# A change to a kernel

A Trainium2 kernel in Tile for eight cores. Each change is traced through the code before it is run; then its result is given, and at the end why.

## The kernel

This version passes the check below. Lines that stand in the diff are not repeated here, as marked.

~~~python
import numpy as np
from concourse import mybir, bass
F32 = mybir.dt.float32
BF16 = mybir.dt.bfloat16
I32 = mybir.dt.int32
ACT = mybir.ActivationFunctionType
ALU = mybir.AluOpType
AX = mybir.AxisListType
T = 500
TP = 512
# ... lines 11 to 17 stand in the diff
    win = 0.54 - 0.46 * np.cos(2.0 * np.pi * n / 99.0)
    k = np.arange(51)
    ang = 2.0 * np.pi * np.outer(n, k) / 100.0
    c = np.zeros((128, NCONST), np.float64)
    c[:100, 0:51] = np.cos(ang) * win[:, None]
    c[:100, 51:102] = -np.sin(ang) * win[:, None]
    c[:, 102:230] = np.eye(128)
    c[:, 230:358] = (np.arange(128)[None, :] >= np.arange(128)[:, None])
    bm = np.zeros((96, 6, 17))
    for h in range(6):
        bm[h * 16:(h + 1) * 16, h, :] = 1.0
# ... lines 29 to 48 stand in the diff
    out = outs[0]
    cb, cf = _consts()
# ... lines 51 to 79 stand in the diff
            nc.gpsimd.dma_start(out=lT[:, :, 41], in_=ins["L0_attn_ln_b"][:].rearrange("(k p) -> p k", p=96))
        wqkv = cp.tile([96, 2, 576], BF16, name="wqkv")
# ... lines 82 to 99 stand in the diff
        wua = cp.tile([128, 8 * 576], BF16, name="wua")
        wda = cp.tile([96, 8 * 768], BF16, name="wda")
        for hf in range(2):
            e0 = hf * 4
            nc.sync.dma_start(out=wga[:, e0 * 576:(e0 + 4) * 576].rearrange("p (e f) -> p e f", e=4),
                              in_=ins["L0_ffn_Wg"][e0:e0 + 4, :, :].rearrange("e (p o) d -> p e (o d)", p=128))
            nc.sync.dma_start(out=wua[:, e0 * 576:(e0 + 4) * 576].rearrange("p (e f) -> p e f", e=4),
                              in_=ins["L0_ffn_Wu"][e0:e0 + 4, :, :].rearrange("e (p o) d -> p e (o d)", p=128))
            for k in range(2):
                nc.sync.dma_start(
                    out=wda[:, e0 * 768:(e0 + 4) * 768].rearrange("p (e k f) -> p e k f", e=4, k=2)[:, :, k, :],
                    in_=ins["L0_ffn_Wd"][e0:e0 + 4, k * 96:(k + 1) * 96, :].rearrange("e p f -> p e f"))
        ident = cst[:, 102:230]
# ... lines 113 to 162 stand in the diff
        st = cp.tile([128, 16], F32, name="st")
        nc.vector.reduce_sum(st[:41, 0:1], Mu[:41, :], axis=AX.X)
# ... lines 165 to 236 stand in the diff
                for k in range(2):
                    for fo in range(3):
# ... lines 239 to 311 stand in the diff
            nc.vector.reciprocal(den[:W, :], den[:W, :])
            at = wp.tile([128, 12, 16], BF16, name="at")
            nc.vector.tensor_tensor(at[:W, :, :], nv[:, :, 0:16], den[:W, :, None].broadcast_to([W, 12, 16]), op=ALU.mult)
# ... lines 315 to 326 stand in the diff
                for k in range(2):
                    nc.tensor.matmul(o, lhsT=win(attnT[:, k, :], hf, jj), rhs=wpr[:, k, :], start=False, stop=False, skip_group_check=True)
            fP.append(P_)
            bs = wp.tile([W, 2, 6], F32, name="bs")
            mv = wp.tile([W, 2, 2], F32, name="mv")
            for jj in range(2):
                nc.vector.bn_stats(bs[:, jj, :], P_[:W, jj * 192:(jj + 1) * 192])
            for jj in range(2):
                nc.vector.bn_aggr(mv[:, jj, :], bs[:, jj, :])
            ve = wp.tile([W, 2], F32, name="ve")
            nc.vector.tensor_scalar(ve[:], mv[:, :, 1], 1e-5, None, op0=ALU.add)
            rs = wp.tile([W, 2], F32, name="rs")
            nc.gpsimd.tensor_tensor(rs[:], ve[:], cfs[:W, 5:7], op=ALU.pow)
            xt = wp.tile([W, 2, 192], BF16, name="xt")
            for jj in range(2):
                nc.vector.tensor_scalar(xt[:, jj, :], P_[:W, jj * 192:(jj + 1) * 192], mv[:, jj, 0:1], rs[:, jj:jj + 1],
                                        op0=ALU.subtract, op1=ALU.mult)
            xP = bank(BF16)
            for k in range(2):
                for jj in range(2):
                    nc.tensor.transpose(xP[:96, k * 256 + jj * 128:k * 256 + jj * 128 + W], xt[:, jj, k * 96:(k + 1) * 96], ident[:W, :W])
# ... lines 348 to 353 stand in the diff
                    nc.tensor.matmul(lgP[:W, jj * 8:jj * 8 + 8], lhsT=x_[:, k, jj, :], rhs=wrT[:, k, :], start=(k == 0), stop=(k == 1))
            lg = lgP[:W, :16].rearrange("p (j e) -> p j e", j=2)
            nmx = wp.tile([W, 2], F32, name="nmx")
            nc.vector.tensor_reduce(nmx[:], lg, axis=AX.X, op=ALU.max, negate=True)
            ex = wp.tile([W, 2, 8], F32, name="ex")
            sm = wp.tile([W, 2], F32, name="sm")
            sel = wp.tile([W, 2, 8], F32, name="sel")
            top = wp.tile([W, 2, 8], F32, name="top")
            cm = wp.tile([W, 2, 8], F32, name="cm")
            sc = wp.tile([W, 2], F32, name="sc")
            for jj in range(2):
                nc.scalar.activation(ex[:, jj, :], lg[:, jj, :], ACT.Exp, bias=nmx[:, jj:jj + 1], accum_out=sm[:, jj:jj + 1])
            for jj in range(2):
                nc.vector.scalar_tensor_tensor(sel[:, jj, :], ebias[:W, :], sm[:, jj:jj + 1], ex[:, jj, :], op0=ALU.mult, op1=ALU.add)
# ... lines 368 to 417 stand in the diff
                                     start=(fo == 0), stop=(fo == 2))
# ... lines 419 to 433 stand in the diff
                (recv,) = cc.sems
                cc.remote_dma_broadcast_einops(every[hf][:], o16[hf][:].rearrange("p j d -> p (j d)"), remote_sem=recv,
                                               repeat="R p f -> S p R f")
# ... lines 437 to 444 stand in the diff
~~~

## The check

Each version is built for the chip and then run in the instruction-level simulator with its race detector on. The run must end, and the outputs must be finite and agree with the reference within bounds. A version can fail by a data race, a semaphore race, a deadlock, NaN or inf, wrong values, a read of memory that it has not written, or a refusal by the build. The simulator fills memory that was never written with NaN and refuses most reads of bytes that still belong to an earlier tile. Tile gives a tile its slot at its first write; tiles of one tag take their slots in the order in which the code first writes them, while other ready work may be reordered; a deadlock over slots is found when the kernel is built.

## Change 1, to the kernel above

~~~diff
--- before.py
+++ after.py
@@ -11,7 +11,7 @@
 W = 125
 def input_shard_spec():
     return {"x": (("core_a", "core_b", "hbm"), None)}
-NCONST = 640
+NCONST = 1024
 def _consts():
     import ml_dtypes
     n = np.arange(100)
@@ -29,20 +29,23 @@
     c[:96, 358:460] = bm.reshape(96, 102)
     c[:, 462:470] = np.arange(8)[None, :]
     c[:, 470:598] = 1.0
-    c[:, 598 + 41] = 1.0
+    c[0, 598 + 41] = 1.0
+    c[1, 598 + 42] = 1.0
+    c[1, 641:833] = 1.0
     f = np.zeros((128, 8), np.float32)
     f[:, 0] = 1e-6
-    f[[40, 41, 104, 105], 0] = np.e
+    f[[40, 41, 42, 104, 105, 106], 0] = np.e
     f[:64, 1] = (1.0 + 1e-5) / 192
     f[64:, 1] = 1.0 / 192
     f[:64, 2] = 1e-10
     f[64:, 2] = 1e-5
-    f[[41, 105], 1] = 0.0
-    f[[41, 105], 2] = 1.0
+    f[[41, 42, 105, 106], 1] = 0.0
+    f[[41, 42, 105, 106], 2] = 1.0
     par = (np.arange(128) // 16) % 2
     f[:, 3] = par == 0
     f[:, 4] = par == 1
     f[:, 5:7] = -0.5
+    f[:, 7] = -1.0
     return c.astype(ml_dtypes.bfloat16), f
 def kernel(tc, ins, outs):
     nc = tc.nc
@@ -51,29 +54,34 @@
     cdram = nc.inline_tensor(cb, name="kconst")
     fdram = nc.inline_tensor(cf, name="kconstf")
     with tc.sbuf_pool(name="cst", bufs=1) as cp, tc.sbuf_pool(name="wk", bufs=2) as wp, \
-            tc.psum_pool(name="psm", bufs=5) as pm_, tc.psum_pool(name="psf", bufs=2) as pf_, \
-            tc.psum_pool(name="psk", bufs=1) as pk_:
-        def bank(dt=F32, pool=pm_):
-            return pool.tile([128, 512 if dt == F32 else 1024], dt, name="bank")
+            tc.psum_pool(name="psc", bufs=3) as psc, tc.psum_pool(name="psm", bufs=3) as psm, \
+            tc.psum_pool(name="psf", bufs=2) as psf:
+        def bank(dt=F32, pool=None):
+            return (pool or psm).tile([128, 512 if dt == F32 else 1024], dt, name="bank")
         def row(ap):
             return ap.rearrange("(o d) -> o d", o=1)
-        xs = cp.tile([125, 4, 160], BF16, name="xs")
-        nc.sync.dma_start(out=xs[:], in_=ins["x"][:, :].flatten().rearrange("(p j s) -> p j s", p=125, j=4))
+        nc.scalar.preload_act_table_set("natural_log_exp_and_others")
+        xs = cp.tile([125, 4, 100], BF16, name="xs")
+        nc.sync.dma_start(out=xs[:], in_=ins["x"][:, :].flatten().rearrange("(j p s) -> p j s", p=125, j=4)[:, :, 0:100])
         cst = cp.tile([128, NCONST], BF16, name="cst")
         nc.scalar.dma_start(out=cst[:], in_=cdram[:, :])
+        dct = cp.tile([13, 40], BF16, name="dct")
+        nc.sync.dma_start(out=dct[:], in_=ins["L0_tok_dct"][:, :])
+        wpj = cp.tile([13, 192], BF16, name="wpj")
+        nc.scalar.dma_start(out=wpj[:], in_=ins["L0_tok_w_proj"][:, :])
         mel4 = cp.tile([40, 2, 51], BF16, name="mel4")
         nc.sync.dma_start(out=mel4[:], in_=ins["L0_tok_mel_filters"][:, None, :].broadcast_to([40, 2, 51]))
         cfs = cp.tile([128, 8], F32, name="cfs")
         nc.scalar.dma_start(out=cfs[:], in_=fdram[:, :])
-        dct = cp.tile([13, 40], BF16, name="dct")
-        nc.gpsimd.dma_start(out=dct[:], in_=ins["L0_tok_dct"][:, :])
-        wpj = cp.tile([13, 192], BF16, name="wpj")
-        nc.sync.dma_start(out=wpj[:], in_=ins["L0_tok_w_proj"][:, :])
         Mu = cp.tile([42, 192], BF16, name="Mu")
         nc.gpsimd.dma_start(out=Mu[40:41, :], in_=row(ins["L0_tok_b_proj"][:]))
         nc.gpsimd.dma_start(out=Mu[41:42, :], in_=row(ins["L0_attn_b_proj"][:]))
-        brow = cp.tile([1, 768], BF16, name="brow")
-        lT = cp.tile([96, 2, 42], BF16, name="lT")
+        brow = cp.tile([2, 768], BF16, name="brow")
+        lT = cp.tile([96, 2, 43], BF16, name="lT")
+        lG = cp.tile([96, 2, 43], BF16, name="lG")
+        nc.vector.memset(lT[:], 0.0)
+        nc.vector.memset(lG[:], 0.0)
+        nc.vector.memset(brow[:], 0.0)
         gcol = cp.tile([96, 2], BF16, name="gcol")
         with nc.allow_non_contiguous_dma("two short columns"):
             nc.gpsimd.dma_start(out=gcol[:], in_=ins["L0_attn_ln_g"][:].rearrange("(k p) -> p k", p=96))
@@ -82,18 +90,19 @@
         nc.sync.dma_start(out=wqkv[:], in_=ins["L0_attn_W_qkv"][:, :].rearrange("(k p) d -> p k d", p=96))
         wgt = cp.tile([96, 2, 192], BF16, name="wgt")
         nc.sync.dma_start(out=wgt[:], in_=ins["L0_attn_W_gate"][:, :].rearrange("(k p) d -> p k d", p=96))
-        nc.gpsimd.dma_start(out=brow[:, 0:576], in_=row(ins["L0_attn_b_qkv"][:]))
-        nc.gpsimd.dma_start(out=brow[:, 576:768], in_=row(ins["L0_attn_b_gate"][:]))
+        nc.gpsimd.dma_start(out=brow[0:1, 0:576], in_=row(ins["L0_attn_b_qkv"][:]))
+        nc.gpsimd.dma_start(out=brow[0:1, 576:768], in_=row(ins["L0_attn_b_gate"][:]))
+        nc.gpsimd.dma_start(out=brow[1:2, 0:192], in_=cdram[1:2, 641:833])
         sgs = cp.tile([128, 576], BF16, name="sgs")
         nc.sync.dma_start(out=sgs[:], in_=ins["L0_ffn_sg"][:, :].rearrange("(p o) d -> p (o d)", p=128))
         sus = cp.tile([128, 576], BF16, name="sus")
         nc.sync.dma_start(out=sus[:], in_=ins["L0_ffn_su"][:, :].rearrange("(p o) d -> p (o d)", p=128))
         sds = cp.tile([96, 2, 384], BF16, name="sds")
         nc.sync.dma_start(out=sds[:], in_=ins["L0_ffn_sd"][:, :].rearrange("(k p) f -> p k f", p=96))
+        wr = cp.tile([8, 192], BF16, name="wr")
+        nc.sync.dma_start(out=wr[:], in_=ins["L0_ffn_w_router"][:, :])
         wpr = cp.tile([96, 2, 192], BF16, name="wpr")
         nc.sync.dma_start(out=wpr[:], in_=ins["L0_attn_W_proj"][:, :].rearrange("(k p) d -> p k d", p=96))
-        wr = cp.tile([8, 192], BF16, name="wr")
-        nc.sync.dma_start(out=wr[:], in_=ins["L0_ffn_w_router"][:, :])
         ebias = cp.tile([128, 8], BF16, name="ebias")
         nc.sync.dma_start(out=ebias[:], in_=row(ins["L0_ffn_expert_bias"][:]).broadcast_to([128, 8]))
         wga = cp.tile([128, 8 * 576], BF16, name="wga")
@@ -113,50 +122,53 @@
         tri = cst[:, 230:358]
         bmask = cst[:96, 358:460]
         ones = cst[:, 470:598]
-        onehot41 = cst[0:1, 598:640]
+        rowsel = cst[0:2, 598:641]
         melT = cp.tile([102, 128], BF16, name="melT")
         nc.vector.memset(melT[:], 0.0)
-        lG = cp.tile([96, 2, 42], BF16, name="lG")
-        nc.gpsimd.memset(lG[:], 0.0)
         logE = cp.tile([128, TP], BF16, name="logE")
+        L2 = cp.tile([128, TP], BF16, name="L2")
         kf = cp.tile([96, 2, TP], BF16, name="kf")
         qf = cp.tile([96, 2, TP], BF16, name="qf")
         q2 = cp.tile([96, 2, 2, TP], BF16, name="q2")
         attnT = cp.tile([96, 2, TP], BF16, name="attnT")
-        nc.gpsimd.memset(logE[:, T:TP], 0.0)
+        def pads(t3):
+            return t3.rearrange("p (h q) -> p h q", h=2)[:, :, 250:256]
+        nc.gpsimd.memset(pads(logE[:]), 0.0)
+        nc.gpsimd.memset(pads(L2[:]), 0.0)
+        vx = cp.tile([128, 4, 12, 17], BF16, name="vx")
+        nc.gpsimd.memset(vx[:, 0:2, :, :], 1.0)
         for t in range(2):
-            nc.gpsimd.memset(kf[:, t, T:TP], 0.0)
-            nc.gpsimd.memset(qf[:, t, T:TP], 0.0)
-            nc.gpsimd.memset(attnT[:, t, T:TP], 0.0)
+            nc.gpsimd.memset(pads(kf[:, t, :]), 0.0)
+            nc.gpsimd.memset(pads(qf[:, t, :]), 0.0)
+            nc.gpsimd.memset(pads(attnT[:, t, :]), 0.0)
             for par in range(2):
-                nc.gpsimd.memset(q2[:, t, par, T:TP], 0.0)
-        vx = [cp.tile([128, 12, 17], BF16, name=f"vx{c}") for c in range(4)]
-        for c in range(4):
-            nc.gpsimd.memset(vx[c][:], 1.0)
+                nc.gpsimd.memset(pads(q2[:, t, par, :]), 0.0)
+        nc.gpsimd.memset(vx[:, 2:4, :, :], 1.0)
         o16 = [cp.tile([128, 2, 192], BF16, name=f"o16{h}") for h in range(2)]
         for h in range(2):
-            nc.gpsimd.memset(o16[h][:], 0.0)
-        dmy = cp.tile([1, 2], F32, name="dmy")
-        nc.vector.memset(dmy[:], 1.0)
-        nc.scalar.activation(dmy[:, 1:2], dmy[:, 0:1], ACT.Ln)
-        pf = bank(BF16)
-        for j in range(4):
-            nc.tensor.transpose(pf[:100, j * 128:j * 128 + 125], xs[:, j, 0:100], ident[:125, :125])
+            nc.gpsimd.memset(o16[h][96:128], 0.0)
+        H = 250
+        def two(ap):
+            return ap.rearrange("p (t q) -> p t q", t=2)
         fr = cp.tile([100, T], BF16, name="fr")
-        pfv = pf[:100, :512].rearrange("s (j p) -> s j p", j=4)[:, :, :125]
-        frv = fr[:, :].rearrange("s (p j) -> s j p", j=4)
-        nc.vector.tensor_copy(frv[:, 0:2, :], pfv[:, 0:2, :])
-        nc.scalar.copy(frv[:, 2:4, :], pfv[:, 2:4, :])
-        pd = bank()
-        nc.tensor.matmul(pd[:102, :T], lhsT=cst[:100, 0:102], rhs=fr[:], start=True, stop=True)
         pw = cp.tile([102, T], BF16, name="pw")
-        nc.scalar.activation(pw[:], pd[:102, :T], ACT.Square)
+        def front_a(h):
+            pf = bank(BF16)
+            for j in range(2):
+                nc.tensor.transpose(pf[:100, j * 128:j * 128 + W], xs[:, 2 * h + j, :], ident[:W, :W])
+            nc.vector.tensor_copy(two(fr[:, h * H:h * H + H]), two(pf[:100, :256])[:, :, :W])
+            pd = bank(pool=psc)
+            nc.tensor.matmul(pd[:102, :H], lhsT=cst[:100, 0:102], rhs=fr[:, h * H:h * H + H], start=True, stop=True)
+            nc.scalar.activation(pw[:, h * H:h * H + H], pd[:102, :H], ACT.Square)
+        def front_b(h):
+            pe = bank(pool=psc)
+            nc.tensor.matmul(pe[:, :H], lhsT=melT[:], rhs=pw[:, h * H:h * H + H], start=True, stop=True)
+            nc.scalar.activation(logE[:, h * 256:h * 256 + H], pe[:, :H], ACT.Ln, bias=cfs[:, 0:1])
+        front_a(0)
+        front_a(1)
         pt = bank(BF16)
         nc.tensor.transpose(pt[:102, :40], mel4[:, :, :].rearrange("p a b -> p (a b)"), ident[:40, :40])
         nc.vector.tensor_copy(melT[:, :].rearrange("p (a c) -> p a c", a=2)[:, :, 0:40], pt[:102, None, :40].broadcast_to([102, 2, 40]))
-        pe = bank()
-        nc.tensor.matmul(pe[:, :T], lhsT=melT[:], rhs=pw[:], start=True, stop=True)
-        nc.scalar.activation(logE[:, :T], pe[:, :T], ACT.Ln, bias=cfs[:, 0:1])
         pm = bank()
         nc.tensor.matmul(pm[:40, :192], lhsT=dct[:], rhs=wpj[:], start=True, stop=True)
         nc.vector.tensor_copy(Mu[:40, :], pm[:40, :192])
@@ -165,72 +177,45 @@
         nc.vector.tensor_scalar(st[:41, 1:2], st[:41, 0:1], 1.0 / 192, None, op0=ALU.mult)
         Mc = cp.tile([41, 192], BF16, name="Mc")
         nc.vector.tensor_scalar(Mc[:], Mu[:41, :], st[:41, 1:2], None, op0=ALU.subtract)
-        sq = cp.tile([96, 2, T], BF16, name="sq")
-        for t in range(2):
-            hcP = bank(pool=pf_)
-            nc.tensor.matmul(hcP[:96, :T], lhsT=Mc[:, t * 96:(t + 1) * 96], rhs=logE[:41, :T], start=True, stop=True)
-            nc.scalar.activation(sq[:, t, :], hcP[:96, :T], ACT.Square)
-        varP = bank(pool=pk_)
-        for t in range(2):
-            nc.tensor.matmul(varP[:, :T], lhsT=ones[:96, :], rhs=sq[:, t, :], start=(t == 0), stop=(t == 1))
-        SR = cp.tile([128, T], F32, name="SR")
-        nc.scalar.activation(SR[:], varP[:, :T], ACT.Ln, bias=cfs[:, 2:3], scale=cfs[:, 1:2])
-        nc.scalar.activation(SR[:], SR[:], ACT.Exp, scale=-0.5)
-        L2 = cp.tile([128, TP], BF16, name="L2")
-        nc.gpsimd.memset(L2[:, T:TP], 0.0)
-        nc.vector.tensor_tensor(L2[:, :T], logE[:, :T], SR[:], op=ALU.mult)
+        front_b(0)
+        front_b(1)
+        sq = cp.tile([96, 2, TP], BF16, name="sq")
+        SR = cp.tile([128, TP], F32, name="SR")
+        for h in range(2):
+            hs_ = slice(h * 256, h * 256 + H)
+            hcP = bank(pool=psc)
+            for t in range(2):
+                nc.tensor.matmul(hcP[:96, t * 256:t * 256 + H], lhsT=Mc[:, t * 96:(t + 1) * 96], rhs=logE[:41, hs_], start=True, stop=True)
+            nc.scalar.activation(sq[:, :, hs_], two(hcP[:96, :])[:, :, :H], ACT.Square)
+            varP = bank(pool=psc)
+            for t in range(2):
+                nc.tensor.matmul(varP[:, :H], lhsT=ones[:96, :], rhs=sq[:, t, hs_], start=(t == 0), stop=(t == 1))
+            nc.scalar.activation(SR[:, hs_], varP[:, :H], ACT.Ln, bias=cfs[:, 2:3], scale=cfs[:, 1:2])
+            nc.scalar.activation(SR[:, hs_], SR[:, hs_], ACT.Exp, scale=-0.5)
+            nc.vector.tensor_tensor(L2[:, hs_], logE[:, hs_], SR[:, hs_], op=ALU.mult)
         pmt = bank(BF16)
         for k in range(2):
             nc.tensor.transpose(pmt[:96, k * 64:k * 64 + 41], Mc[:, k * 96:(k + 1) * 96], ident[:41, :41])
-        nc.vector.tensor_copy(lG[:, :, 0:41], pmt[:96, :128].rearrange("p (k m) -> p k m", k=2)[:, :, 0:41])
+        nc.vector.tensor_copy(lG[:, :, 0:41], two(pmt[:96, :128])[:, :, 0:41])
         for k in range(2):
             nc.vector.tensor_scalar(lT[:, k, 0:41], lG[:, k, 0:41], gcol[:, k:k + 1], None, op0=ALU.mult)
-        MW = cp.tile([106, 768], BF16, name="MW")
+        MW = cp.tile([107, 768], BF16, name="MW")
+        wC = bank()
+        for k in range(2):
+            nc.tensor.matmul(wC[64:107, :192], lhsT=lG[:, k, :], rhs=wgt[:, k, :], start=(k == 0), stop=False)
+        nc.tensor.matmul(wC[64:107, :192], lhsT=rowsel, rhs=brow[:, 576:768], start=False, stop=True)
+        nc.vector.tensor_copy(MW[64:107, 576:768], wC[64:107, :192])
         wA = bank()
         for k in range(2):
-            nc.tensor.matmul(wA[:42, :384], lhsT=lT[:, k, :], rhs=wqkv[:, k, 0:384], start=(k == 0), stop=False)
-        nc.tensor.matmul(wA[:42, :384], lhsT=onehot41, rhs=brow[:, 0:384], start=False, stop=True)
-        nc.scalar.copy(MW[:42, 0:384], wA[:42, :384])
+            nc.tensor.matmul(wA[:43, :384], lhsT=lT[:, k, :], rhs=wqkv[:, k, 0:384], start=(k == 0), stop=False)
+        nc.tensor.matmul(wA[:43, :384], lhsT=rowsel, rhs=brow[:, 0:384], start=False, stop=True)
+        nc.vector.tensor_copy(MW[:43, 0:384], wA[:43, :384])
         wB = bank()
         for k in range(2):
-            nc.tensor.matmul(wB[:42, :192], lhsT=lT[:, k, :], rhs=wqkv[:, k, 384:576], start=(k == 0), stop=False)
-        nc.tensor.matmul(wB[:42, :192], lhsT=onehot41, rhs=brow[:, 384:576], start=False, stop=True)
-        nc.vector.tensor_copy(MW[:42, 384:576], wB[:42, :192])
-        wC = bank()
-        for k in range(2):
-            nc.tensor.matmul(wC[64:106, :192], lhsT=lG[:, k, :], rhs=wgt[:, k, :], start=(k == 0), stop=False)
-        nc.tensor.matmul(wC[64:106, :192], lhsT=onehot41, rhs=brow[:, 576:768], start=False, stop=True)
-        nc.vector.tensor_copy(MW[64:106, 576:768], wC[64:106, :192])
-        th = cp.tile([96, 2, T], BF16, name="th")
-        for t in range(2):
-            zP = bank()
-            nc.tensor.matmul(zP[:96, :T], lhsT=MW[64:106, 576 + t * 96:576 + (t + 1) * 96], rhs=L2[64:106, :T], start=True, stop=True)
-            nc.scalar.activation(th[:, t, :], zP[:96, :T], ACT.Tanh, scale=0.5)
-        for t in range(2):
-            kP = bank()
-            nc.tensor.matmul(kP[:96, :T], lhsT=MW[:42, 192 + t * 96:192 + (t + 1) * 96], rhs=L2[:42, :T], start=True, stop=True)
-            kk = wp.tile([96, T], BF16, name="kk")
-            nc.vector.scalar_tensor_tensor(kk[:], th[:, t, :], 1.0, kP[:96, :T], op0=ALU.add, op1=ALU.mult)
-            ek = wp.tile([96, T], BF16, name="ek")
-            nc.scalar.activation(ek[:], kk[:], ACT.Exp, scale=0.5)
-            rk = wp.tile([96, T], BF16, name="rk")
-            nc.vector.tensor_scalar(rk[:], kk[:], 0.0, 0.5, op0=ALU.max, op1=ALU.mult)
-            nc.vector.scalar_tensor_tensor(kf[:, t, :T], ek[:], 1.0, rk[:], op0=ALU.min, op1=ALU.add)
-        for t in range(2):
-            qP = bank()
-            nc.tensor.matmul(qP[:96, :T], lhsT=MW[:42, t * 96:(t + 1) * 96], rhs=L2[:42, :T], start=True, stop=True)
-            eq = wp.tile([96, T], BF16, name="eq")
-            nc.scalar.activation(eq[:], qP[:96, :T], ACT.Exp)
-            rq = wp.tile([96, T], BF16, name="rq")
-            nc.scalar.activation(rq[:], qP[:96, :T], ACT.Relu)
-            nc.vector.scalar_tensor_tensor(qf[:, t, :T], eq[:], 1.0, rq[:], op0=ALU.min, op1=ALU.add)
-            for par in range(2):
-                nc.vector.tensor_scalar(q2[:, t, par, :T], qf[:, t, :T], cfs[:96, 3 + par:4 + par], None, op0=ALU.mult)
-        for c in range(4):
-            vP = bank()
-            nc.tensor.matmul(vP[:, :192], lhsT=L2[:42, c * W:c * W + 128], rhs=MW[:42, 384:576], start=True, stop=True)
-            nc.scalar.copy(vx[c][:W, :, 0:16], vP[:W, :192].rearrange("p (h d) -> p h d", h=12))
-        def expert_weights(g_ap, u_ap, d_ap):
+            nc.tensor.matmul(wB[:43, :192], lhsT=lT[:, k, :], rhs=wqkv[:, k, 384:576], start=(k == 0), stop=False)
+        nc.tensor.matmul(wB[:43, :192], lhsT=rowsel, rhs=brow[:, 384:576], start=False, stop=True)
+        nc.vector.tensor_copy(MW[:43, 384:576], wB[:43, :192])
+        def expert_weights(g_ap, u_ap, d_ap, dscale=None):
             res = []
             for nm, ap in (("wgT", g_ap), ("wuT", u_ap)):
                 tp = bank(BF16)
@@ -239,73 +224,108 @@
                         nc.tensor.transpose(tp[:96, (k * 3 + fo) * 128:(k * 3 + fo + 1) * 128], ap(fo, k), ident)
                 w = wp.tile([96, 2, 384], BF16, name=nm, bufs=3)
                 eng = nc.vector.tensor_copy if nm == "wgT" else nc.scalar.copy
-                eng(w[:], tp[:96, :768].rearrange("p (k f) -> p k f", k=2))
+                eng(w[:], two(tp[:96, :768]))
                 res.append(w)
             tp = bank(BF16)
             for fo in range(3):
                 for k in range(2):
                     nc.tensor.transpose(tp[:, fo * 192 + k * 96:fo * 192 + k * 96 + 96], d_ap(k, fo), ident[:96, :96])
             w = wp.tile([128, 3, 192], BF16, name="wdT", bufs=3)
-            nc.vector.tensor_copy(w[:], tp[:, :576].rearrange("p (o d) -> p o d", o=3))
+            src = tp[:, :576].rearrange("p (o d) -> p o d", o=3)
+            if dscale is None:
+                nc.vector.tensor_copy(w[:], src)
+            else:
+                nc.vector.tensor_scalar(w[:], src, dscale, None, op0=ALU.mult)
             res.append(w)
             return res
         wS = expert_weights(lambda fo, k: sgs[:, fo * 192 + k * 96:fo * 192 + k * 96 + 96],
                             lambda fo, k: sus[:, fo * 192 + k * 96:fo * 192 + k * 96 + 96],
-                            lambda k, fo: sds[:, k, :].rearrange("p (f o) -> p f o", o=3)[:, :, fo])
+                            lambda k, fo: sds[:, k, :].rearrange("p (f o) -> p f o", o=3)[:, :, fo], dscale=0.5)
         pr = bank(BF16)
         for k in range(2):
             nc.tensor.transpose(pr[:96, k * 8:k * 8 + 8], wr[:, k * 96:k * 96 + 96], ident[:8, :8])
         wrT = cp.tile([96, 2, 8], BF16, name="wrT")
-        nc.vector.tensor_copy(wrT[:], pr[:96, :16].rearrange("p (k e) -> p k e", k=2))
-        kvP = bank(pool=pk_)
-        S = None
-        for c in range(4):
-            c0 = c * W
-            A = []
+        nc.vector.tensor_copy(wrT[:], two(pr[:96, :16]))
+        th = cp.tile([96, 2, TP], BF16, name="th")
+        def qkv(h):
+            hs_ = slice(h * 256, h * 256 + H)
+            zP = bank(pool=psc)
+            for t in range(2):
+                nc.tensor.matmul(zP[:96, t * 256:t * 256 + H], lhsT=MW[64:107, 576 + t * 96:576 + (t + 1) * 96], rhs=L2[64:107, hs_], start=True, stop=True)
+            nc.scalar.activation(th[:, :, hs_], two(zP[:96, :])[:, :, :H], ACT.Tanh, scale=0.5)
+            kP = bank(pool=psc)
+            for t in range(2):
+                nc.tensor.matmul(kP[:96, t * 256:t * 256 + H], lhsT=MW[:43, 192 + t * 96:192 + (t + 1) * 96], rhs=L2[:43, hs_], start=True, stop=True)
+            kk = wp.tile([96, 2, H], BF16, name="kk")
+            nc.vector.scalar_tensor_tensor(kk[:], th[:, :, hs_], 1.0, two(kP[:96, :])[:, :, :H], op0=ALU.add, op1=ALU.mult)
+            ek = wp.tile([96, 2, H], BF16, name="ek")
+            nc.scalar.activation(ek[:], kk[:], ACT.Exp, scale=0.5)
+            qP = bank(pool=psc)
+            for t in range(2):
+                nc.tensor.matmul(qP[:96, t * 256:t * 256 + H], lhsT=MW[:43, t * 96:(t + 1) * 96], rhs=L2[:43, hs_], start=True, stop=True)
+            eq = wp.tile([96, 2, H], BF16, name="eq")
+            nc.scalar.activation(eq[:], two(qP[:96, :])[:, :, :H], ACT.Exp, bias=cfs[:96, 7:8])
+            nc.vector.scalar_tensor_tensor(qf[:, :, hs_], eq[:], 1.0, two(qP[:96, :])[:, :, :H], op0=ALU.min, op1=ALU.max)
+            for par in range(2):
+                nc.vector.tensor_scalar(q2[:, :, par, hs_], qf[:, :, hs_], cfs[:96, 3 + par:4 + par], None, op0=ALU.mult)
+            rk = wp.tile([96, 2, H], BF16, name="rk")
+            nc.vector.tensor_scalar(rk[:], kk[:], 0.0, 0.5, op0=ALU.max, op1=ALU.mult)
+            nc.vector.scalar_tensor_tensor(kf[:, :, hs_], ek[:], 1.0, rk[:], op0=ALU.min, op1=ALU.add)
+            vP = bank()
+            for j in range(2):
+                c = 2 * h + j
+                nc.tensor.matmul(vP[:, j * 192:j * 192 + 192], lhsT=L2[:43, h * 256 + j * W:h * 256 + j * W + 128], rhs=MW[:43, 384:576], start=True, stop=True)
+            nc.scalar.copy(vx[:W, 2 * h:2 * h + 2, :, 0:16], vP[:W, :384].rearrange("p (j h d) -> p j h d", j=2, h=12))
+        kvP = bank(pool=psf)
+        A, S = {}, {}
+        def scores(c):
+            c0 = 256 * (c // 2) + W * (c % 2)
             for r in range(3):
-                sP = bank()
+                sP = bank(pool=psc)
                 for t in range(2):
                     nc.tensor.matmul(sP[:, t * 256:t * 256 + 256].rearrange("p (a q) -> p a q", a=2),
                                      lhsT=kf[32 * r:32 * r + 32, t, c0:c0 + 128],
                                      rhs=q2[32 * r:32 * r + 32, t, :, c0:c0 + 128], start=True, stop=True)
                 a = wp.tile([128, 4, 128], BF16, name=f"A{r}")
                 sv = sP[:, :].rearrange("p (a q) -> p a q", a=4)
-                if r == 0:
+                if r == 2:
                     nc.vector.tensor_tensor(a[:], sv, tri[:, None, :].broadcast_to([128, 4, 128]), op=ALU.mult)
                 else:
                     nc.scalar.copy(a[:], sv)
                     nc.gpsimd.affine_select(a[:], a[:], pattern=[[0, 4], [1, 128]], compare_op=ALU.is_ge,
                                             fill=0.0, base=0, channel_multiplier=-1)
-                A.append(a)
+                A[c, r] = a
+        def state(c):
+            c0 = 256 * (c // 2) + W * (c % 2)
+            ktP = bank(BF16)
+            for t in range(2):
+                nc.tensor.transpose(ktP[:W, t * 96:t * 96 + 96], kf[:, t, c0:c0 + W], ident[:96, :96])
+            kt = wp.tile([128, 192], BF16, name="kt")
+            nc.scalar.copy(kt[:W, :], ktP[:W, :192])
+            for t in range(2):
+                nc.tensor.matmul(kvP[:96, t * 102:t * 102 + 102], lhsT=kt[:W, t * 96:t * 96 + 96],
+                                 rhs=vx[:W, c, 6 * t:6 * t + 6, :].rearrange("p h d -> p (h d)"),
+                                 start=(c == 0 and t == 0), stop=(c == 2), skip_group_check=True)
+            S[c] = wp.tile([96, 2, 102], BF16, name="S")
+            nc.vector.tensor_tensor(S[c][:], two(kvP[:96, :204]), bmask[:, None, :].broadcast_to([96, 2, 102]), op=ALU.mult)
+        def av(c):
+            c0 = 256 * (c // 2) + W * (c % 2)
             nP = bank()
             first = True
             if c > 0:
                 for t in range(2):
-                    nc.tensor.matmul(nP[:, t * 102:t * 102 + 102], lhsT=qf[:, t, c0:c0 + 128], rhs=S[:, t, :],
+                    nc.tensor.matmul(nP[:, t * 102:t * 102 + 102], lhsT=qf[:, t, c0:c0 + 128], rhs=S[c - 1][:, t, :],
                                      start=first, stop=False, skip_group_check=True)
                     first = False
             n = 0
-            for r in range(3):
+            for r in (2, 0, 1):
                 for t in range(2):
                     for par in range(2):
-                        h = 6 * t + 2 * r + par
+                        hd = 6 * t + 2 * r + par
                         n += 1
-                        nc.tensor.matmul(nP[:, h * 17:h * 17 + 17], lhsT=A[r][:W, 2 * t + par, :], rhs=vx[c][:W, h, :],
+                        nc.tensor.matmul(nP[:, hd * 17:hd * 17 + 17], lhsT=A[c, r][:W, 2 * t + par, :], rhs=vx[:W, c, hd, :],
                                          start=first, stop=(n == 12), skip_group_check=True)
                         first = False
-            if c < 3:
-                ktP = bank(BF16)
-                for t in range(2):
-                    nc.tensor.transpose(ktP[:W, t * 96:t * 96 + 96], kf[:, t, c0:c0 + W], ident[:96, :96])
-                kt = wp.tile([128, 192], BF16, name="kt")
-                nc.scalar.copy(kt[:W, :], ktP[:W, :192])
-                for t in range(2):
-                    nc.tensor.matmul(kvP[:96, t * 102:t * 102 + 102], lhsT=kt[:W, t * 96:t * 96 + 96],
-                                     rhs=vx[c][:W, 6 * t:6 * t + 6, :].rearrange("p h d -> p (h d)"),
-                                     start=(c == 0 and t == 0), stop=(c == 2), skip_group_check=True)
-                S = wp.tile([96, 2, 102], BF16, name="S")
-                nc.vector.tensor_tensor(S[:], kvP[:96, :204].rearrange("p (t f) -> p t f", t=2),
-                                        bmask[:, None, :].broadcast_to([96, 2, 102]), op=ALU.mult)
             nv = nP[:W, :204].rearrange("p (h d) -> p h d", h=12)
             den = wp.tile([128, 12], F32, name="den")
             nc.vector.tensor_scalar(den[:W, :], nv[:, :, 16], 1e-6, None, op0=ALU.add)
@@ -315,12 +335,15 @@
             atP = bank(BF16)
             for t in range(2):
                 nc.tensor.transpose(atP[:96, t * 128:t * 128 + W], at[:W, 6 * t:6 * t + 6, :].rearrange("p h d -> p (h d)"), ident[:W, :W])
-            nc.vector.tensor_copy(attnT[:, :, c0:c0 + W], atP[:96, :256].rearrange("p (t q) -> p t q", t=2)[:, :, :W])
+            nc.scalar.copy(attnT[:, :, c0:c0 + W], two(atP[:96, :256])[:, :, :W])
         def win(ap, hf, jj):
-            return ap[:, 250 * hf:250 * hf + 256].rearrange("p (q j) -> p q j", j=2)[:, :, jj]
+            return ap[:, 256 * hf:256 * hf + 256].rearrange("p (q j) -> p q j", j=2)[:, :, jj]
         fP, xf, cmb, cact = [], [], [], []
-        for hf in range(2):
-            P_ = bank(pool=pf_)
+        key = cp.tile([1, 8], F32, name="key")
+        ks = cp.tile([1, 8], F32, name="ks")
+        eid = cp.tile([1, 8], I32, name="eid")
+        def post(hf):
+            P_ = bank(pool=psf)
             for jj in range(2):
                 o = P_[:, jj * 192:(jj + 1) * 192]
                 nc.tensor.matmul(o, lhsT=win(logE[:42, :], hf, jj), rhs=Mu[:], start=(jj == 0), stop=False, skip_group_check=True)
@@ -348,6 +371,8 @@
             x_ = cp.tile([96, 2, 2, W], BF16, name=f"xf{hf}")
             nc.vector.tensor_copy(x_[:], xP[:96, :512].rearrange("p (k j q) -> p k j q", k=2, j=2)[:, :, :, :W])
             xf.append(x_)
+        def route(hf):
+            x_ = xf[hf]
             lgP = bank()
             for jj in range(2):
                 for k in range(2):
@@ -368,50 +393,56 @@
                 nc.vector.max(top[:, jj, :], sel[:, jj, :])
                 nc.vector.scalar_tensor_tensor(cm[:, jj, :], sel[:, jj, :], top[:, jj, 1:2], ex[:, jj, :], op0=ALU.is_ge, op1=ALU.mult,
                                                accum_out=sc[:, jj:jj + 1])
-            ac = wp.tile([W, 2, 8], BF16, name="ac")
+            ac = cp.tile([W, 2, 8], BF16, name=f"ac{hf}")
             nc.vector.tensor_scalar(ac[:], cm[:], 0.0, None, op0=ALU.is_gt)
             cact.append(ac)
+            if hf == 0:
+                ctP = bank()
+                for jj in range(2):
+                    nc.tensor.matmul(ctP[:1, :8], lhsT=ones[:W, 0:1], rhs=ac[:, jj, :], start=(jj == 0), stop=(jj == 1))
+                nc.vector.scalar_tensor_tensor(key[:], ctP[:1, :8], 8.0, cst[0:1, 462:470], op0=ALU.mult, op1=ALU.add)
+                nc.vector.max(ks[:], key[:])
+                nc.vector.tensor_copy(eid[:], ks[:])
+                nc.vector.tensor_scalar(eid[:], eid[:], 7, None, op0=ALU.bitwise_and)
             rd = wp.tile([W, 2], F32, name="rd")
             nc.vector.scalar_tensor_tensor(rd[:], sm[:], 1e-9, sc[:], op0=ALU.mult, op1=ALU.add)
             nc.vector.reciprocal(rd[:], rd[:])
             cb_ = cp.tile([W, 2, 8], F32, name=f"cmb{hf}")
             nc.vector.tensor_tensor(cb_[:], cm[:], rd[:, :, None].broadcast_to([W, 2, 8]), op=ALU.mult)
             cmb.append(cb_)
-            if hf == 0:
-                ctP = bank()
-                for jj in range(2):
-                    nc.tensor.matmul(ctP[:1, :8], lhsT=ones[:W, 0:1], rhs=ac[:, jj, :], start=(jj == 0), stop=(jj == 1))
-                key = cp.tile([1, 8], F32, name="key")
-                nc.vector.scalar_tensor_tensor(key[:], ctP[:1, :8], 8.0, cst[0:1, 462:470], op0=ALU.mult, op1=ALU.add)
-                ks = cp.tile([1, 8], F32, name="ks")
-                nc.vector.max(ks[:], key[:])
-                eid = cp.tile([1, 8], I32, name="eid")
-                nc.vector.tensor_copy(eid[:], ks[:])
-                nc.vector.tensor_scalar(eid[:], eid[:], 7, None, op0=ALU.bitwise_and)
-        def ffn_h(hf, w):
+        def ffn_h(hf, w, form="silu"):
             hs = wp.tile([128, 3, 250], BF16, name="hs", bufs=3)
             x_ = xf[hf]
             for fo in range(3):
-                P_ = bank()
+                P_ = bank(pool=psc)
                 for i in range(2):
                     for k in range(2):
                         nc.tensor.matmul(P_[:, i * 256:i * 256 + 250], lhsT=w[i][:, k, fo * 128:(fo + 1) * 128],
                                          rhs=x_[:, k, :, :].rearrange("p j q -> p (j q)"), start=(k == 0), stop=(k == 1))
                 sg = wp.tile([128, 250], BF16, name="sg", bufs=3)
-                nc.scalar.activation(sg[:], P_[:, 0:250], ACT.Silu)
-                nc.vector.tensor_tensor(hs[:, fo, :], sg[:], P_[:, 256:506], op=ALU.mult)
+                if form == "tanh":
+                    nc.scalar.activation(sg[:], P_[:, 0:250], ACT.Tanh, scale=0.5)
+                    t1 = wp.tile([128, 250], BF16, name="t1", bufs=2)
+                    nc.vector.scalar_tensor_tensor(t1[:], sg[:], 1.0, P_[:, 0:250], op0=ALU.add, op1=ALU.mult)
+                    nc.vector.tensor_tensor(hs[:, fo, :], t1[:], P_[:, 256:506], op=ALU.mult)
+                else:
+                    nc.scalar.activation(sg[:], P_[:, 0:250], ACT.Silu)
+                    if form == "twice":
+                        nc.vector.scalar_tensor_tensor(hs[:, fo, :], sg[:], 2.0, P_[:, 256:506], op0=ALU.mult, op1=ALU.mult)
+                    else:
+                        nc.vector.tensor_tensor(hs[:, fo, :], sg[:], P_[:, 256:506], op=ALU.mult)
             return hs
         acc = [cp.tile([128, 2, 192], F32, name=f"acc{h}") for h in range(2)]
         def shared(hf):
-            hs = ffn_h(hf, wS)
+            hs = ffn_h(hf, wS, "tanh" if hf == 0 else "twice")
             for jj in range(2):
                 for fo in range(3):
                     nc.tensor.matmul(fP[hf][:W, jj * 192:(jj + 1) * 192], lhsT=hs[:, fo, jj * W:jj * W + W], rhs=wS[2][:, fo, :],
                                      start=False, stop=(jj == 1 and fo == 2), skip_group_check=True)
-            nc.scalar.copy(acc[hf][:W, :, :], fP[hf][:W, :384].rearrange("p (j d) -> p j d", j=2))
+            nc.scalar.copy(acc[hf][:W, :, :], two(fP[hf][:W, :384]))
         def routed(hf, w, e, dst):
             hs = ffn_h(hf, w)
-            yP = bank(pool=pk_)
+            yP = bank()
             for jj in range(2):
                 for fo in range(3):
                     nc.tensor.matmul(yP[:W, jj * 192:(jj + 1) * 192], lhsT=hs[:, fo, jj * W:jj * W + W], rhs=w[2][:, fo, :],
@@ -419,15 +450,10 @@
             for jj in range(2):
                 nc.vector.scalar_tensor_tensor(dst[:W, jj, :], yP[:W, jj * 192:(jj + 1) * 192],
                                                cmb[hf][:, jj, bass.ds(e, 1)], acc[hf][:W, jj, :], op0=ALU.mult, op1=ALU.add)
-        shared(0)
-        wE, es = [], []
-        for i in range(2):
-            e = nc.values_load(eid[0:1, i:i + 1], engines=[mybir.EngineType.PE, mybir.EngineType.DVE], min_val=0, max_val=7)
-            es.append(e)
-            wE.append(expert_weights(lambda fo, k: wga[:, bass.ds(e * 576 + fo * 192 + k * 96, 96)],
-                                     lambda fo, k: wua[:, bass.ds(e * 576 + fo * 192 + k * 96, 96)],
-                                     lambda k, fo: wda[:, bass.ds(e * 768 + k * 384 + fo, 128, 3)]))
-            routed(0, wE[i], e, acc[0] if i == 0 else o16[0])
+        def routed_weights(e):
+            return expert_weights(lambda fo, k: wga[:, bass.ds(e * 576 + fo * 192 + k * 96, 96)],
+                                  lambda fo, k: wua[:, bass.ds(e * 576 + fo * 192 + k * 96, 96)],
+                                  lambda k, fo: wda[:, bass.ds(e * 768 + k * 384 + fo, 128, 3)])
         every = [cp.tile([128, 8, 384], BF16, name=f"every{h}") for h in range(2)]
         def send(hf):
             with tc.collective(replica_groups=[list(range(8))], shared_outs=[every[hf][:]], sems=1) as cc:
@@ -437,8 +463,56 @@
                 cc.wait_inc(recv, 16, acquire=[every[hf][:]])
             ov = out[:, 250 * hf:250 * hf + 250, :].rearrange("r (p j) d -> p r (j d)", j=2)
             nc.sync.dma_start(out=ov, in_=every[hf][:W, :, :])
+        qkv(0)
+        scores(0)
+        state(0)
+        qkv(1)
+        scores(1)
+        av(0)
+        state(1)
+        scores(2)
+        av(1)
+        state(2)
+        post(0)
+        scores(3)
+        av(2)
+        route(0)
+        av(3)
+        shared(0)
+        PEe, DVEe = mybir.EngineType.PE, mybir.EngineType.DVE
+        es = [nc.values_load(eid[0:1, i:i + 1], engines=[PEe, DVEe], min_val=0, max_val=7) for i in range(2)]
+        post(1)
+        route(1)
+        wE = [routed_weights(es[0])]
+        shared(1)
+        ct2 = bank()
+        for hf in range(2):
+            for jj in range(2):
+                nc.tensor.matmul(ct2[:1, :8], lhsT=ones[:W, 0:1], rhs=cact[hf][:, jj, :], start=(hf + jj == 0), stop=(hf + jj == 2))
+        xa = cp.tile([1, 8], F32, name="xa")
+        xm = cp.tile([1, 8], F32, name="xm")
+        xn = cp.tile([1, 1], F32, name="xn")
+        xk = cp.tile([1, 8], F32, name="xk")
+        xo = cp.tile([1, 8], F32, name="xo")
+        xi = cp.tile([1, 9], I32, name="xi")
+        nc.vector.tensor_scalar(xa[:], ct2[:1, :8], 0.5, None, op0=ALU.is_gt)
+        nc.vector.scalar_tensor_tensor(xm[:], key[:], ks[:, 1:2], xa[:], op0=ALU.is_lt, op1=ALU.mult, accum_out=xn[:])
+        nc.vector.scalar_tensor_tensor(xk[:], xm[:], 8.0, cst[0:1, 462:470], op0=ALU.mult, op1=ALU.add)
+        nc.vector.max(xo[:], xk[:])
+        nc.vector.tensor_copy(xi[:, 0:8], xo[:])
+        nc.vector.tensor_copy(xi[:, 8:9], xn[:])
+        nc.vector.tensor_scalar(xi[:, 0:8], xi[:, 0:8], 7, None, op0=ALU.bitwise_and)
+        nx = nc.values_load(xi[0:1, 8:9], min_val=0, max_val=6)
+        with tc.If(nx > 0):
+            with tc.For_i(0, nx) as i:
+                e = nc.values_load(xi[0:1, bass.ds(i, 1)], engines=[PEe, DVEe], min_val=0, max_val=7)
+                w = routed_weights(e)
+                for hf in range(2):
+                    routed(hf, w, e, acc[hf])
+        routed(0, wE[0], es[0], acc[0])
+        wE.append(routed_weights(es[1]))
+        routed(0, wE[1], es[1], o16[0])
         send(0)
-        shared(1)
         routed(1, wE[0], es[0], acc[1])
         routed(1, wE[1], es[1], o16[1])
         send(1)
~~~

### Trace

1. Hunks in order.
- Constants: `NCONST` 1024; one-hot rows 0 and 1; ones at `c[1, 641:833]`; `f` rows 42 and 106; `f[:, 7] = -1`.
- Pools: `psc` 3, `psm` 3, `psf` 2. `xs` is read in token order; `brow` has two rows; `lT` and `lG` have 43 columns.
- Layout: 500 tokens stand as two halves of 250 at columns 0 and 256, with pads. `vx` is one tile.
- Front end in halves; `MW` has 107 rows; `expert_weights` takes `dscale`.
- Attention becomes `qkv`, `scores`, `state`, `av`; the tail becomes `post` and `route`; `ffn_h` takes `form`.
- A new loop over extra experts (`xi`, `nx`), and a new call order.

2. PSUM total: 3 + 3 + 2 = 8 banks of 2 KiB. A bf16 bank of 1024 elements is also 2 KiB. The PSUM page gives 8 banks, so it fits exactly. SBUF growth is small (`cst` 2 KiB per partition, `vx` 1,632 bytes), and no sum is needed.

3. Token order. The old load had token 4p+j and `fr` undid it. The new load `"(j p s) -> p j s"` has token 125j+p. `front_a(h)` transposes `xs[:, 2 * h + j, :]` to `pf` columns j*128..+125 and copies to `fr[h*250 + j*125 + q]`, which is token 250h+125j+q. The page says an odd-count transpose zeroes the next half-word: columns 125 and 253, outside the read `[:, :, :W]`. Sizes 125 agree on both sides.

4. Does row 42 carry the +1 for q? `rowsel = cst[0:2, 598:641]` is 43 wide; row 0 selects column 41 and row 1 column 42 (offset 640). `brow` is zeroed whole, then row 0 and `brow[1:2, 0:192]` arrive by DMA. `lT[:, :, 42]` is zero from the memset and nothing else writes it. So `MW[42, 0:192]` is 1 and `MW[42, 192:576]` is 0. `L2` row 42: `melT` column 42 stays zero, bias e, Ln gives 1; scale 0 and bias 1 give SR = exp(0) = 1. Thus qP = q+1. `min(exp(q'-1), 1)` then `max` with q': for q<0, exp(q) ≥ q+1, giving exp(q); for q>0, q+1. That equals the old `min(exp(q),1)+relu(q)`. The gate uses rows 64..106: `brow[1, 576:768]` is zero, so row 106 adds nothing.

5. Operand legality. `wC[64:107]` starts at partition 64, M=43. `MW[64:107]` with `L2[64:107]` starts both operands at 64. `rowsel` and `brow` both start at 0 with K=2. `o16[h][96:128]` starts at 96. The `qf` operation has only one PSUM input (`qP`), as the PSUM page requires; `kk` likewise. GpSimd touches only SBUF tiles, among them pads, `vx`, `a`. The `dct` load moves from GpSimd to sync, and the DMA page allows casts only from GpSimd. Whether `L0_tok_dct` is bf16 is not printed. `mel4`, `wpj` and `x` already go by sync to bf16 tiles, and nothing printed points to a different dtype here.

6. Are pads written before the 128-wide reads? Chunk 1: c0=125, columns 125..252; 250..252 are pads. Chunk 3: c0=381, columns 381..508; 506..508 are pads. `pads` covers 250..255 and 506..511 in `logE`, `L2`, `kf`, `qf`, `attnT` and `q2`. Chunk 0 reads 0..127, all from `qkv(0)`; chunk 2 reads 256..383, from `qkv(1)`, called before `scores(2)`. `win` takes 256*hf..+256, pads included. Every byte has a writer.

7. Groups sharing a bank, among them `hcP`, `zP`, `kP`, `qP`, `vP`. The second `start=True` clears bits of the whole bank, not data, and the first group has already stopped; nothing accumulates afterwards. `kvP` starts only at c=0, t=0; t=1 finds clear bits and overwrites; later chunks add. `nP` has one start in either branch. `ct2`: hf+jj runs 0, 1, 1, 2, so one start and one stop at the last.

8. Slot order, by tag with `bufs=2`. `A{r}`: chunks 0 and 1 are written, `av(0)` frees the first before `scores(2)`, and `av(1)` precedes `scores(3)`. `S`: S0 (state 0), S1, then `av(1)` reads S0 before `state(2)` writes S2; `av(2)` reads S1, `av(3)` S2. `psf`: `kvP`, then P_ of `post(0)`, then P_ of `post(1)`, which needs `kvP`; its last reader is `state(2)`, earlier in the code. `shared(0)` reads `fP[0]` and `shared(1)` reads `fP[1]`; no cycle. `psc` and `psm` tiles are consumed shortly after writing.

9. Expert weights, `bufs=3`: `wS`, `wE[0]`, the loop's `w`, then `wE[1]`. The fourth can take the slot of `wS`, whose last reader is `shared(1)`, ahead of the loop. `wE[0]` stays to the end in its own slot. No wait points forward.

10. Shared FFN scale. `wS[2]` is halved. "tanh": x(1+tanh(x/2)) = 2·silu(x), times up, times 0.5. "twice": 2·silu·up, times 0.5. Routed weights have no `dscale` and use plain silu.

11. Extra experts. `key` is 8·count+id over half 0, `ks[:, 1:2]` the second largest. `xm` marks experts with `key` below it and total count above 0.5; `xn` counts them, at most 6. `xk` = 8·xm+id sorts marked ones first, and `& 7` yields ids. `xi[:, 0:8]` and `xi[:, 8:9]` are both written before `values_load`. In the loop, trip 0 reads `xi[0]`, trip nx-1 the last marked one; `routed` adds in place to `acc[hf]`, which `shared(0)` and `shared(1)` have filled, and `cmb` of both halves exists. With nx=0 the `tc.If` skips the loop. No expert is counted twice: marked ones exclude `es[0]` and `es[1]`. `tc.For_i(0, nx)` leaves out the step; its default is not printed, and no verdict rests on it.

12. Register values. `es` is loaded for PE and DVE after `route(0)` wrote `eid`; the users are PE transposes and DVE's `cmb` scalar, both in that list. `nx` is loaded without an engine list and steers the block; the builder's default is unseen.

13. `o16` is now memset only in 96..127. The broadcast reads all 128 rows: 0..124 come from `routed(0, wE[1], ...)` and `routed(1, wE[1], ...)`, whose `dst[:W]` write follows the memset; 125..127 keep zero. `send(0)` comes after `routed(0, wE[1], es[1], o16[0])`, `send(1)` after its own. `vx` column 16 keeps 1.0, because the copy writes only `0:16`.

14. Chunk maths in `av`: head 6t+2r+par uses `A[c, r][:W, 2t+par, :]`, matching the layout of `sP` (t·256, par·128). The order (2, 0, 1) alters only the order of sums. `r == 2` is masked by `tri`, the others by `affine_select`, with the same causal condition.

15. Weighing. No step left a fault. The riskiest new access is the read of `L2[:43, ...]` with row 42 and pad columns; it is closed by `f[[40, 41, 42, 104, 105, 106], 0] = np.e` and `nc.gpsimd.memset(pads(L2[:]), 0.0)`. Remaining doubt lies in the dynamic loop inside `tc.If` and in the unprinted dtype of `dct`, the latter of which would appear as a build refusal. The forecast is a pass.

Verdict before the run: it passes the check (chance of passing: 77 in 100).

### Result

The version passed the check.

## Why change 1 passed

A near version read memory that it had not written, or went out of bounds:

~~~text
concourse.bass_interp.WorkerFailure: Worker process crashed during simulation: 1 (exit code 1), 2 (exit code 1), 3 (exit code 1), 4 (exit code 1), 5 (exit code 1), 6 (exit code 1), 7 (exit code 1), 8 (exit code 1)
Worker 1 raised RuntimeError: Attempt to read data for sbuf tensor attnT_171 (id: 34) accessed memory that's partially uninitialized
(The other workers' errors are in this exception's `raised`, and on stderr.)
~~~

From that version to this one (the hunks that bear on the fault; 5 others are left out):

~~~diff
--- before.py
+++ after.py
@@ -132,13 +132,16 @@
         q2 = cp.tile([96, 2, 2, TP], BF16, name="q2")
         attnT = cp.tile([96, 2, TP], BF16, name="attnT")
-        nc.gpsimd.memset(logE[:, T:TP], 0.0)
-        nc.gpsimd.memset(L2[:, T:TP], 0.0)
+        def pads(t3):
+            return t3.rearrange("p (h q) -> p h q", h=2)[:, :, 250:256]
+        nc.gpsimd.memset(pads(logE[:]), 0.0)
+        nc.gpsimd.memset(pads(L2[:]), 0.0)
         vx = cp.tile([128, 4, 12, 17], BF16, name="vx")
         nc.gpsimd.memset(vx[:, 0:2, :, :], 1.0)
-        nc.gpsimd.memset(kf[:, :, T:TP], 0.0)
-        nc.gpsimd.memset(qf[:, :, T:TP], 0.0)
-        nc.gpsimd.memset(attnT[:, :, T:TP], 0.0)
         for t in range(2):
-            nc.gpsimd.memset(q2[:, t, :, T:TP], 0.0)
+            nc.gpsimd.memset(pads(kf[:, t, :]), 0.0)
+            nc.gpsimd.memset(pads(qf[:, t, :]), 0.0)
+            nc.gpsimd.memset(pads(attnT[:, t, :]), 0.0)
+            for par in range(2):
+                nc.gpsimd.memset(pads(q2[:, t, par, :]), 0.0)
         nc.gpsimd.memset(vx[:, 2:4, :, :], 1.0)
         o16 = [cp.tile([128, 2, 192], BF16, name=f"o16{h}") for h in range(2)]
@@ -307,5 +310,5 @@
             nc.vector.tensor_tensor(S[c][:], two(kvP[:96, :204]), bmask[:, None, :].broadcast_to([96, 2, 102]), op=ALU.mult)
         def av(c):
-            c0 = c * W
+            c0 = 256 * (c // 2) + W * (c % 2)
             nP = bank()
             first = True
@@ -335,5 +338,5 @@
             nc.scalar.copy(attnT[:, :, c0:c0 + W], two(atP[:96, :256])[:, :, :W])
         def win(ap, hf, jj):
-            return ap[:, 250 * hf:250 * hf + 256].rearrange("p (q j) -> p q j", j=2)[:, :, jj]
+            return ap[:, 256 * hf:256 * hf + 256].rearrange("p (q j) -> p q j", j=2)[:, :, jj]
         fP, xf, cmb, cact = [], [], [], []
         key = cp.tile([1, 8], F32, name="key")
~~~

The place most easily broken is `win(attnT[:, k, :], hf, jj)` in `post(0)`. The window is 256 columns wide for 250 tokens. The call order is `av(0)`, `av(1)`, `post(0)`, and only then `av(2)` and `av(3)`.

In the near version `av` used `c0 = c * W`, so half 1 began at column 250. `win` read `250 * hf` to +256, that is 0..255 for half 0. `av(0)` and `av(1)` had filled 0..249, and the memset covered only 500..511. Columns 250..255 belonged to `av(2)`, which comes after `post(0)`. The message names `attnT_171` as partially uninitialized; it names no reading instruction, but in the printed code this matmul operand is the only read of `attnT`.

Here `c0 = 256 * (c // 2) + W * (c % 2)` puts half 1 at 256. `win` reads `256 * hf` to +256, and `pads(attnT[:, t, :])` zeroes 250..255 and 506..511. Every byte of half 0's window then has a writer ahead of `post(0)`.

The earlier passing kernel also had `250 * hf`, but its post loop ran after all four chunks of the attention loop, so columns 250..255 were already written.

The deciding rule, that a matmul operand's read of never-written SBUF is refused, comes from the check and the message.

On a chip. No chip run of this version is shown, and a pass in the simulator leaves that open.

The trace in hindsight. Step 6 decided it: it checks the 128-wide reads and the `win` span against the `pads` columns. It closes on "Every byte has a writer" without testing that `post(0)` runs before `av(2)`, and step 15 names `L2` as the riskiest read instead of `attnT`, so the real risk was closed by addresses, not by order.

Step 2 is false in "SBUF growth is small (`cst` 2 KiB per partition": that is the total; `cst` grows 384 × 2 = 768 bytes, and `vx` stays at 1,632.

Step 14 is false in "alters only the order of sums": each head has its own 17 columns of `nP` and one `A` matmul, so the order (2, 0, 1) changes only which head is written first, and no sum is reordered.

Steps 5, 11 and 12 left open an unprinted `dct` dtype, the `tc.For_i` step and the `values_load` default. The pass shows that the build accepted all three; whether the loop body ran for these inputs is not shown.

To carry over. When a stage is moved ahead of later chunks of its producer, recompute the full width of its padded read against what is written by that point in the code, including the columns beyond its own tokens.
